# A change to a kernel

A Trainium2 kernel in Tile for eight cores. Each change is traced through the code before it is run; then its result is given, and at the end why.

## The inputs

From the reference program:

~~~python
kernel_name = 'mk_xattn_seq_d2_seqx_r4_04096b'
~~~

The reference program's inputs, by name, type and shape, before any split over the cores:

~~~text
x: bfloat16 [32, 112, 320]
ctx_2048: bfloat16 [32, 375, 512]
fside_S_0: bfloat16 [112]
L0_xattn_Wq: bfloat16 [320, 320]
L0_xattn_Wk: bfloat16 [320, 512]
L0_xattn_Wv: bfloat16 [320, 512]
L0_xattn_Wk_ip: bfloat16 [320, 512]
L0_xattn_Wv_ip: bfloat16 [320, 512]
L0_xattn_Wo: bfloat16 [320, 320]
L0_xattn_bo: bfloat16 [320]
L1_xattn_W_q: bfloat16 [320, 320]
L1_xattn_W_k: bfloat16 [512, 320]
L1_xattn_W_v: bfloat16 [512, 320]
L1_xattn_W_k_ip: bfloat16 [512, 320]
L1_xattn_W_v_ip: bfloat16 [512, 320]
L1_xattn_W_out: bfloat16 [320, 320]
L1_xattn_b_out: bfloat16 [320]
~~~

## The kernel

This version passes the check below.

~~~python
import ml_dtypes
import numpy as np
from concourse import mybir
import concourse.bass as bass
F32 = mybir.dt.float32
BF = mybir.dt.bfloat16
AF = mybir.ActivationFunctionType
ALU = mybir.AluOpType
AX = mybir.AxisListType
SH = ("core_a", "core_b", "hbm")
NB, S, C, T, E, H = 4, 112, 320, 375, 512, 20
TXT0, TXT1 = 77, 371
KP = 400
OFF = (0, 128, 192)
ROWS0 = (128, 128, 119)
ROWS1 = (128, 128, 115)
LIM0 = (4.0 * 60.0) ** 2
LIM1 = (4.0 * 37.0) ** 2
C1 = 6.0
def input_shard_spec():
    return {"x": (SH, None, None), "ctx_2048": (SH, None, None)}
def _tables():
    p = np.arange(128)
    k = p % 32
    ident = np.eye(128)
    bones = (p[:, None] // 16 == p[None, :] // 16)
    b4 = ((k >= 16) & (k < 20)) * 1.0
    def strip(cols):
        t = np.zeros((128, 72))
        for c, v in cols.items():
            t[:, c] = v
        return t
    mt = (p < 77) * 1.0
    ss = [strip({31: mt, 32: 1 - mt}), strip({32: 1.0}), strip({31: 1.0, 39: 1.0}), strip({31: 1.0}), strip({31: b4})]
    c = np.arange(32)
    def sel(f):
        return np.concatenate([f(k[:, None], c[None, :], g) for g in range(5)], 1) * 1.0
    s0 = sel(lambda r, c, g: r == 2 * g + c // 16)
    s1 = sel(lambda r, c, g: ((r == g) & (c < 16)) | ((r == 8 + g) & (c >= 16) & (c < 20)))
    s4 = sel(lambda r, c, g: (r == g) & (c >= 16) & (c < 20))
    tb = np.concatenate([bones, ident] + ss + [s0, s1, s4], 1).astype(np.float32).astype(ml_dtypes.bfloat16)
    mA = (p // 16 % 2 == 0) * 1.0
    fl = np.where((k >= 8) & (k < 13), 1e-24, 1.0)
    tf = np.stack([mA, 1 - mA, mt, 1 - mt, 0.25 * b4, 0.5 * b4, fl], 1)
    return np.ascontiguousarray(tb), np.ascontiguousarray(tf.astype(np.float32))
def kernel(tc, ins, outs):
    nc = tc.nc
    out = outs[0]
    tb_np, tf_np = _tables()
    tb_d = nc.inline_tensor(tb_np)
    tf_d = nc.inline_tensor(tf_np)
    cx = ins["ctx_2048"][:, :, :].rearrange("b t c -> (b t) c")
    xf = ins["x"][:, :, :].rearrange("b t c -> (b t) c")
    pools = []
    def pool(name, bufs=1, psum=False):
        cm = tc.psum_pool(name=name, bufs=bufs) if psum else tc.sbuf_pool(name=name, bufs=bufs)
        pools.append(cm)
        return cm.__enter__()
    shr = pool("shr", 1)
    fix = pool("fix", 1)
    cst = pool("cst")
    wk = pool("wk", 2)
    vp = pool("vp", 2)
    pp = pool("pp", 16)
    kp0 = pool("kp0", 2)
    prp = pool("prp", 6)
    psc = pool("psc", 2, True)
    pacc = pool("pacc", 1, True)
    pgen = pool("pgen", 2, True)
    def ct(shape, dt, name):
        return cst.tile(shape, dt, name=name)
    tb = ct([128, tb_np.shape[1]], BF, "tb")
    tf = ct([128, tf_np.shape[1]], F32, "tf")
    bones, ident = tb[:, 0:128], tb[:, 128:256]
    def strip(i, first):
        o = 256 + 72 * i + 31 - first
        return tb[:, o:o + 32]
    def selm(i, g):
        o = 256 + 360 + 160 * i + 32 * g
        return tb[:, o:o + 32]
    def pair_tile(name):
        return shr.tile([128, 2, 4, C], BF, name=name, tag=name)
    def wT(t, src):
        nc.sync.dma_start_transpose(t, src[:, :])
        return t
    def sqT(name, src, rows):
        t = ct([128, 3, rows], BF, name)
        nc.sync.dma_start_transpose(t[:, 0:2, :], src[:, 0:256])
        nc.sync.dma_start_transpose(t[:, 2:3, :], src[:, 192:320])
        return t
    ctxT = ct([128, 4, 1536], BF, "ctxT")
    ctxE = ct([128, 4, 16], BF, "ctxE")
    nc.gpsimd.memset(ctxT[:, :, 1500:1536], 0.0)
    def ctx_piece(a, b):
        nc.sync.dma_start_transpose(ctxT[:, :, a:b], cx[a:b, :])
    def wload(t, src):
        nc.sync.dma_start(out=t, in_=src[:, :].rearrange("(k p) c -> p k c", p=128))
        return t
    e0, e1, e2, e3 = [pair_tile(f"e{i}") for i in range(4)]
    WkT = wT(e0[:, 0], ins["L0_xattn_Wk"])
    ctx_piece(0, 384)
    WkiT = wT(e0[:, 1], ins["L0_xattn_Wk_ip"])
    nc.scalar.dma_start(out=tb[:], in_=tb_d[:, :])
    nc.scalar.dma_start(out=tf[:], in_=tf_d[:, :])
    xT = sqT("xT", xf, 448)
    WqT = sqT("WqT", ins["L0_xattn_Wq"], C)
    WviT = wT(e1[:, 0], ins["L0_xattn_Wv_ip"])
    WvT = wT(e1[:, 1], ins["L0_xattn_Wv"])
    ctx_piece(384, 768)
    wo_n = ct([128, 3, C], BF, "wo_n")
    Wo = ins["L0_xattn_Wo"]
    nc.sync.dma_start(out=wo_n[:, 0:2, :], in_=Wo[0:256, :].rearrange("(k p) c -> p k c", p=128))
    nc.sync.dma_start(out=wo_n[0:64, 2, :], in_=Wo[256:320, :])
    bo = ct([128, 3], BF, "bo")
    for i in range(3):
        nc.scalar.dma_start(out=bo[:, i:i + 1], in_=ins["L0_xattn_bo"][OFF[i]:OFF[i] + 128].unsqueeze(1))
    ctx_piece(768, 1136)
    ctx_piece(1136, 1488)
    nc.sync.dma_start_transpose(ctxE[:], cx[1484:1500, :])
    nc.vector.tensor_copy(ctxT[:, :, 1488:1500], ctxE[:, :, 4:16])
    Wki1 = wload(e2[:, 0], ins["L1_xattn_W_k_ip"])
    Wk1 = wload(e2[:, 1], ins["L1_xattn_W_k"])
    Wv1 = wload(e3[:, 0], ins["L1_xattn_W_v"])
    Wvi1 = wload(e3[:, 1], ins["L1_xattn_W_v_ip"])
    Wq1 = ct([128, 3, C], BF, "Wq1")
    nc.sync.dma_start(out=Wq1[:, 0:2, :], in_=ins["L1_xattn_W_q"][0:256, :].rearrange("(k p) c -> p k c", p=128))
    nc.sync.dma_start(out=Wq1[:, 2, :], in_=ins["L1_xattn_W_q"][192:320, :])
    Wout = ct([128, 5, C], BF, "Wout")
    nc.gpsimd.memset(Wout[:], 0.0)
    for j in range(4):
        nc.sync.dma_start(
            out=Wout[32 * j:32 * j + 16, :, :],
            in_=ins["L1_xattn_W_out"][:, :].rearrange("(g j d) c -> j d g c", j=4, d=16)[j])
    bout = ct([1, C], BF, "bout")
    nc.sync.dma_start(out=bout[:], in_=ins["L1_xattn_b_out"][:].unsqueeze(0))
    mbc = ct([128, S], BF, "mbc")
    nc.sync.dma_start(out=mbc[:], in_=ins["fside_S_0"][:].unsqueeze(0).broadcast_to([128, S]))
    KT1 = ct([128, 3, NB, KP], BF, "KT1")
    nc.gpsimd.memset(KT1[:, :, :, T:KP], 0.0)
    V1 = ct([128, NB, 3, H, 32], BF, "V1")
    nc.gpsimd.memset(V1[:, :, :, :, 20:32], 0.0)
    U = ct([128, NB, 3, T + 1], BF, "U")
    xTb = ct([128, 3, 448], BF, "xTb")
    x1T = ct([128, 3, 448], BF, "x1T")
    WoT = ct([128, 5, C], BF, "WoT")
    q2 = [ct([128, 3, NB, 2, S], BF, f"q2_{l}") for l in range(2)]
    thr = [ct([128, NB, 3], F32, f"thr{l}") for l in range(2)]
    qmx = [ct([128, NB, 3], F32, f"qmx{l}") for l in range(2)]
    res = ct([S, NB, C], BF, "res")
    def gen():
        return pgen.tile([128, 512], F32, name="gen")
    cnt = [0]
    def evac(o, i, eng=None):
        if eng is None:
            cnt[0] += 1
            eng = "a" if cnt[0] % 2 else "v"
        if eng == "a":
            nc.scalar.activation(o, i, AF.Copy)
        else:
            nc.vector.tensor_copy(o, i)
    def kproj(dst, W, b, t0, t1, mc):
        g = gen()
        n = t1 - t0
        for kc in range(4):
            nc.tensor.matmul(g[:, 0:n], W[:, kc, OFF[mc]:OFF[mc] + 128], ctxT[:, kc, b * T + t0:b * T + t1],
                             start=kc == 0, stop=kc == 3)
        nc.vector.tensor_copy(dst[:, mc, t0:t1], g[:, 0:n])
    def kproj0(dst, b, mc):
        g = gen()
        for t0, t1, W in ((0, TXT0, WkT), (TXT0, T, WkiT)):
            for kc in range(4):
                nc.tensor.matmul(g[:, t0:t1], W[:, kc, OFF[mc]:OFF[mc] + 128], ctxT[:, kc, b * T + t0:b * T + t1],
                                 start=kc == 0, stop=kc == 3)
        nc.vector.tensor_copy(dst[:, mc, 0:T], g[:, 0:T])
    def vproj(W, b, tk):
        g = gen()
        for kc in range(4):
            a = b * T + tk * 128
            nc.tensor.matmul(g[:, 0:C], ctxT[:, kc, a:a + 128], W[:, kc, :], start=kc == 0, stop=kc == 3)
        return g[:, 0:C].rearrange("p (h d) -> p h d", h=H)
    def limits(l, b, K):
        m = wk.tile([128, 3], F32, name="mabs")
        nc.vector.tensor_reduce(m[:], K[:, :, 0:T], AX.X, ALU.max, apply_absolute_value=True)
        m2 = wk.tile([128, 4], BF, name="m2")
        nc.vector.tensor_tensor(m2[:, 0:3], m[:], m[:], ALU.mult)
        g = gen()
        nc.tensor.matmul(g[:, 0:3], bones, m2[:, 0:3], start=True, stop=True)
        r = thr[l][:, b, :]
        nc.vector.tensor_scalar(r, g[:, 0:3], (1.0 / LIM0, 1.0 / LIM1)[l], 1e-20, ALU.mult, ALU.add)
        nc.vector.reciprocal(r, r)
        return r
    def qproj(l, b, W, src, lim):
        g = gen()
        for mc in range(3):
            for kc in range(3):
                lo = 64 if kc == 2 else 0
                nc.tensor.matmul(g[:, mc * S:(mc + 1) * S], W[lo:128, kc, OFF[mc]:OFF[mc] + 128],
                                 src[lo:128, kc, b * S:(b + 1) * S], start=kc == 0, stop=kc == 2)
        gq = g[:, 0:3 * S]
        sq = wk.tile([128, 3 * S], BF, name="sq")
        nc.scalar.activation(sq[:], gq, AF.Square)
        qs = wk.tile([128, 3, 2, S], BF, name="qs")
        for e in range(2):
            nc.scalar.activation(qs[:, :, e, :], gq.rearrange("p (m s) -> p m s", m=3), AF.Copy, scale=tf[:, e:e + 1])
        qn = gen()
        nc.tensor.matmul(qn[:, 0:3 * S], bones, sq[:], start=True, stop=True)
        qv = qn[:, 0:3 * S].rearrange("p (m s) -> p m s", m=3)
        gt = wk.tile([128, 3, S], BF, name="gt")
        nc.vector.tensor_tensor(gt[:], qv, lim.unsqueeze(2).broadcast_to([128, 3, S]), ALU.is_le)
        nc.vector.tensor_tensor(q2[l][:, :, b], qs[:], gt[:].unsqueeze(2).broadcast_to([128, 3, 2, S]), ALU.mult)
        nc.vector.tensor_reduce(qmx[l][:, b, :], qv, AX.X, ALU.max)
    G_MC = (0, 0, 1, 1, 2)
    G_R = (0, 2, 0, 2, 2)
    GO = (0, 2, 1, 3, 4)
    class Scores:
        def __init__(self, l):
            self.l = l
        def pair(self, b, blks, K):
            ps = psc.tile([128, 2, 512], F32, name="ps")
            p = pp.tile([128, 2, 2, 224], BF, name="p")
            n = len(blks)
            for s, (g, tk) in enumerate(blks):
                mc, r0 = G_MC[g], G_R[g]
                for r in range(2):
                    lo = 32 * (r0 + r)
                    nc.tensor.matmul(ps[:, r, s * 224:(s + 1) * 224],
                                     K[lo:lo + 32, mc, tk * 128:(tk + 1) * 128],
                                     q2[self.l][lo:lo + 32, mc, b, :, :], start=True, stop=True)
            src = ps[:, :, 0:224 * n].rearrange("p r (s q) -> p s r q", s=n)
            if self.l:
                nc.scalar.activation(p[:, 0:n], src, AF.Exp, scale=0.25, bias=mC1[:])
            else:
                nc.scalar.activation(p[:, 0:n], src, AF.Exp, scale=0.25)
            return [(k, (p, s)) for s, k in enumerate(blks)]
    mC1 = ct([128, 1], F32, "mC1")
    nc.gpsimd.memset(mC1[:], -C1)
    def pv(acc, c0, blocks, rows, stat, first=None, **kw):
        for tk in range(3):
            p, s = blocks[tk]
            n = rows[tk]
            for j in range(4):
                st = tk == 0 if first is None else (first and tk == 0)
                nc.tensor.matmul(acc[32 * j:32 * j + 32, c0:c0 + S], stat(tk, j)[0:n],
                                 p[0:n, s, j // 2, (j % 2) * S:(j % 2 + 1) * S], start=st, stop=tk == 2,
                                 tile_position=(0, 32 * j), skip_group_check=first is not None)
    def spread(i, F, g, o):
        for j in range(4):
            nc.tensor.matmul(o[32 * j:32 * j + 32], selm(i, g)[32 * j:32 * j + 32], F[32 * j:32 * j + 32, :],
                             start=True, stop=True, tile_position=(32 * j, 32 * j))
    def spread_mul(i, F, dst, other, dt=None):
        for g0, g1 in ((0, 4), (4, 5)):
            n = (g1 - g0) * S
            gx = gen()
            for g in range(g0, g1):
                spread(i, F, g, gx[:, (g - g0) * S:(g - g0 + 1) * S])
            nc.vector.tensor_tensor(dst[:, g0:g1, :], gx[:, 0:n].rearrange("p (g s) -> p g s", s=S), other[:, g0:g1, :], ALU.mult)
    GB = {0: 0, 2: 1, 1: 2, 3: 3}
    wo_e = shr.tile([128, 3, H, 2, 16], BF, name="wo_e", tag="big")
    nc.gpsimd.memset(wo_n[64:128, 2, :], 0.0)
    for cc in range(3):
        nc.gpsimd.tensor_copy(wo_e[:, cc], wo_n[:, cc].rearrange("p (h d) -> p h d", h=H).unsqueeze(2).broadcast_to([128, H, 2, 16]))
    for i in range(3):
        nc.gpsimd.tensor_scalar(xTb[:, i, :], xT[:, i, :], bo[:, i:i + 1], None, ALU.add)
    SEQ = [(0, 0), (0, 1), (0, 2), (2, 0), (2, 1), (2, 2), (1, 0), (1, 1), (1, 2), (3, 0), (3, 1), (3, 2),
           (4, 0), (4, 1), (4, 2)]
    class L0:
        def __init__(self, b):
            self.b = b
        def proj(self):
            b = self.b
            def k(mc):
                if mc == 0:
                    self.K = kp0.tile([128, 3, KP], BF, name="KT0")
                    nc.gpsimd.memset(self.K[:, :, T:KP], 0.0)
                kproj0(self.K, b, mc)
            def q():
                qproj(0, b, WqT, xT, limits(0, b, self.K))
            def v(i):
                if i == 0:
                    self.V = vp.tile([128, 3, H, 32], BF, name="V0")
                    nc.gpsimd.memset(self.V[:, 1:3, :, 0:16], 0.0)
                    nc.vector.tensor_scalar(self.V[:, 0, :, 0:16], vproj(WvT, b, 0), tf[:, 2:3], None, ALU.mult)
                elif i == 1:
                    nc.vector.tensor_scalar(self.V[:, 0, :, 16:32], vproj(WviT, b, 0), tf[:, 3:4], None, ALU.mult)
                else:
                    nc.vector.tensor_copy(self.V[:, i - 1, :, 16:32], vproj(WviT, b, i - 1))
            return [lambda i=i: k(i) for i in range(3)] + [q] + [lambda i=i: v(i) for i in range(4)]
        def steps(self):
            b = self.b
            d = {}
            def s(i):
                d.update(sc0.pair(b, SEQ[2 * i:2 * i + 2], self.K))
            def v(i):
                if i == 0:
                    self.A = pacc.tile([128, 512], F32, name="accA")
                    self.B = pacc.tile([128, 512], F32, name="accB")
                    self.pvs = wk.tile([128, 5, S], BF, name="pvs")
                g = GO[i]
                blk = [d[g, tk] for tk in range(3)]
                pv(self.B, S, blk, ROWS0, lambda tk, j: strip(0 if tk == 0 else 1, 2 * i), first=i == 0)
                if i == 4:
                    pv(self.B, 0, blk, ROWS0, lambda tk, j: self.V[:, tk, 4 * g + j, :], first=False)
                else:
                    pv(self.A, i * S, blk, ROWS0, lambda tk, j: self.V[:, tk, 4 * g + j, :])
            def e1():
                self.F = wk.tile([128, S], BF, name="F")
                zc = wk.tile([128, S], F32, name="zc")
                nc.vector.tensor_scalar(zc[:], self.B[:, S:2 * S], 1e-30, None, ALU.max)
                nc.scalar.activation(self.pvs[:, 0:4, :], self.A[:, 0:4 * S].rearrange("p (g s) -> p g s", s=S), AF.Copy)
                nc.scalar.activation(self.pvs[:, 4, :], self.B[:, 0:S], AF.Copy)
                nc.vector.reciprocal(zc[:], zc[:])
                nc.vector.tensor_copy(self.F[:], zc[:])
            def e2():
                self.o0 = wk.tile([128, 5, S], BF, name="o0")
                spread_mul(0, self.F, self.o0, self.pvs)
            def e3():
                gx = gen()
                for cc in range(3):
                    for i in range(5):
                        nc.tensor.matmul(gx[:, cc * S:(cc + 1) * S], WoT[:, GO[i], OFF[cc]:OFF[cc] + 128], self.o0[:, i, :],
                                         start=i == 0, stop=i == 4)
                nc.vector.tensor_tensor(x1T[:, :, b * S:(b + 1) * S], gx[:, 0:3 * S].rearrange("p (c s) -> p c s", c=3),
                                        xTb[:, :, b * S:(b + 1) * S], ALU.add)
            sl = [lambda i=i: s(i) for i in range(8)]
            vl = [lambda i=i: v(i) for i in range(5)]
            return sl, vl, [e1, e2, e3]
    def wo_prep():
        for g in range(5):
            t = pgen.tile([128, 1024], BF, name="gen")
            for cc in range(3):
                n = 64 if cc == 2 else 128
                nc.tensor.transpose(t[:, cc * 128:cc * 128 + n], wo_e[0:n, cc, 4 * g:4 * g + 4].rearrange("p h u d -> p (h u d)"),
                                    ident[0:n, 0:n])
            evac(WoT[:, g, :], t[:, 0:C])
    ctxS = ct([128, 4, NB, 4, 32], BF, "ctxS")
    Vip = ct([128, NB, C + 16], BF, "Vip")
    rn = ct([128, NB], F32, "rn")
    def ip_prep():
        nc.gpsimd.memset(ctxS[:], 0.0)
        sqS = shr.tile([128, 4, NB, 4, 32], BF, name="sqS", tag="big")
        nc.gpsimd.memset(sqS[:], 0.0)
        nc.gpsimd.memset(Vip[:, :, C:C + 16], 0.0)
        for kc in range(4):
            src = ctxT[:, kc, 0:1500].rearrange("p (b t) -> p b t", b=NB)[:, :, TXT1:T].unsqueeze(2).broadcast_to([128, NB, 4, 4])
            nc.gpsimd.tensor_copy(ctxS[:, kc, :, :, 16:20], src)
            nc.gpsimd.tensor_tensor(sqS[:, kc, :, :, 16:20], ctxS[:, kc, :, :, 16:20], ctxS[:, kc, :, :, 16:20], ALU.mult)
        gn = gen()
        for b in range(NB):
            for kc in range(4):
                nc.tensor.matmul(gn[:, b:b + 1], sqS[:, kc, b].rearrange("p j c -> p (j c)"), strip(3, 0)[:, 0:1],
                                 start=kc == 0, stop=kc == 3)
        nm = wk.tile([128, NB], F32, name="nm")
        nc.vector.tensor_scalar(nm[:], gn[:, 0:NB], 1e-24, None, ALU.max)
        nc.scalar.activation(nm[:], nm[:], AF.Sqrt)
        nc.vector.reciprocal(nm[:], nm[:])
        nc.vector.tensor_scalar(rn[:], nm[:], tf[:, 5:6], None, ALU.mult)
        for b in range(NB):
            g = gen()
            for kc in range(4):
                nc.tensor.matmul(g[:, 0:C], ctxS[:, kc, b].rearrange("p j c -> p (j c)"), Wvi1[:, kc, :], start=kc == 0, stop=kc == 3)
            evac(Vip[:, b, 0:C], g[:, 0:C])
    def l1_proj(b):
        def k(mc):
            kproj(KT1[:, :, b], Wk1, b, 0, TXT1, mc)
        def v(tk):
            nc.vector.tensor_copy(V1[:, b, tk, :, 0:16], vproj(Wv1, b, tk))
        def gram(k):
            g = gen()
            a = b * T + k * 128
            n = T - k * 128
            for kc in range(4):
                nc.tensor.matmul(g[:, 0:n], ctxT[:, kc, a:a + 128], ctxT[:, kc, a:a + n], start=kc == 0, stop=kc == 3)
            m = min(128, n)
            nc.vector.tensor_copy(U[:, b, k, k * 128:k * 128 + m], g[:, 0:m])
            if n > 128:
                nc.vector.tensor_scalar(U[:, b, k, (k + 1) * 128:T], g[:, 128:n], 2.0, None, ALU.mult)
            nc.gpsimd.tensor_scalar(V1[:, b, k, :, 16:20], U[:, b, k, TXT1:T].unsqueeze(1).broadcast_to([128, H, 4]),
                                    1.0 if k == 2 else 0.5, 1.0, ALU.mult, ALU.mult)
        return [lambda i=i: k(i) for i in range(3)] + [lambda i=i: v(i) for i in range(3)] + [lambda i=i: gram(i) for i in range(3)]
    def kip_proj():
        for mc in range(3):
            g = gen()
            for kc in range(4):
                nc.tensor.matmul(g[:, 0:16], Wki1[:, kc, OFF[mc]:OFF[mc] + 128],
                                 ctxT[:, kc, 0:1500].rearrange("p (b t) -> p b t", b=NB)[:, :, TXT1:T], start=kc == 0, stop=kc == 3)
            nc.vector.tensor_copy(KT1[:, mc, :, TXT1:T], g[:, 0:16].rearrange("p (b t) -> p b t", b=NB))
    class L1:
        def __init__(self, b):
            self.b = b
        def q(self):
            qproj(1, self.b, Wq1, x1T, limits(1, self.b, KT1[:, :, self.b]))
        def steps(self):
            b = self.b
            d = {}
            st = self
            def s(i):
                d.update(sc1.pair(b, SEQ[2 * i:2 * i + 2], KT1[:, :, b]))
            def v(i):
                if i == 0:
                    st.A = pacc.tile([128, 512], F32, name="accA")
                    st.B = pacc.tile([128, 512], F32, name="accB")
                    st.pvs = wk.tile([128, 5, S], BF, name="pvs")
                g = GO[i]
                blk = [d[g, tk] for tk in range(3)]
                pv(st.B, S, blk, ROWS1, lambda tk, j: strip(2, i), first=i == 0)
                if i == 4:
                    pv(st.B, 0, blk, ROWS1, lambda tk, j: V1[:, b, tk, 4 * g + j, :], first=False)
                else:
                    pv(st.A, i * S, blk, ROWS1, lambda tk, j: V1[:, b, tk, 4 * g + j, :])
            pr = {}
            def u(i, m):
                g = GO[i]
                n = ROWS1[m]
                up = gen()
                for k in range(m + 1):
                    p, sl = d[g, k]
                    kn = ROWS1[k]
                    nc.tensor.matmul(up[0:n, 0:448], U[0:kn, b, k, m * 128:m * 128 + n],
                                     p[0:kn, sl].rearrange("p r q -> p (r q)"), start=k == 0, stop=k == m)
                p, sl = d[g, m]
                t = prp.tile([128, 1, 2, 224], BF, name="pr")
                nc.vector.tensor_tensor(t[0:n, 0], up[0:n, 0:448].rearrange("p (r q) -> p r q", r=2), p[0:n, sl], ALU.mult)
                pr[i, m] = (t, 0)
            def n(i):
                pv(st.B, 2 * S, [pr[i, m] for m in range(3)], ROWS1, lambda tk, j: strip(3, 8 + i), first=False)
            def e1():
                zc = wk.tile([128, S], F32, name="zc")
                n2 = wk.tile([128, S], F32, name="n2")
                nc.vector.tensor_scalar(zc[:], st.B[:, S:2 * S], 1e-30, None, ALU.max)
                nc.scalar.activation(st.pvs[:, 0:4, :], st.A[:, 0:4 * S].rearrange("p (g s) -> p g s", s=S), AF.Copy)
                nc.scalar.activation(st.pvs[:, 4, :], st.B[:, 0:S], AF.Copy)
                nc.vector.reciprocal(zc[:], zc[:])
                nc.vector.tensor_tensor(n2[:], st.B[:, 2 * S:3 * S], zc[:], ALU.mult)
                nc.vector.tensor_tensor(n2[:], n2[:], zc[:], ALU.mult)
                nc.vector.tensor_scalar(n2[:], n2[:], tf[:, 6:7], None, ALU.max)
                nc.scalar.activation(n2[:], n2[:], AF.Sqrt)
                nc.vector.reciprocal(n2[:], n2[:])
                st.F = wk.tile([128, S], BF, name="F")
                nc.vector.tensor_tensor(st.F[:], n2[:], zc[:], ALU.mult)
            def e2():
                st.ob = wk.tile([128, 5, S], BF, name="ob")
                spread_mul(1, st.F, st.ob, st.pvs)
                st.sr = wk.tile([128, 5, S], BF, name="sr")
                nc.gpsimd.tensor_scalar(st.sr[:], st.ob[:], rn[:, b:b + 1], 1.0, ALU.mult, ALU.mult)
            def e3():
                fu = wk.tile([128, 5, S], BF, name="fu")
                for i0, i1 in ((0, 2), (2, 5)):
                    gx = gen()
                    for i in range(i0, i1):
                        mc, r0 = G_MC[GO[i]], G_R[GO[i]]
                        for j in range(4):
                            lo = 32 * (r0 + j // 2)
                            nc.tensor.matmul(gx[32 * j:32 * j + 32, (i - i0) * S:(i - i0 + 1) * S], KT1[lo:lo + 32, mc, b, TXT1 - 16:TXT1 + 16],
                                             q2[1][lo:lo + 32, mc, b, j % 2, :], start=True, stop=True, tile_position=(lo, 32 * j))
                    n = (i1 - i0) * S
                    nc.vector.scalar_tensor_tensor(fu[:, i0:i1, :].rearrange("p g s -> p (g s)"), gx[:, 0:n], tf[:, 4:5],
                                                   st.sr[:, i0:i1, :].rearrange("p g s -> p (g s)"), ALU.mult, ALU.add)
                st.pe = wk.tile([128, 5, S], BF, name="pe")
                nc.scalar.activation(st.pe[:], fu[:], AF.Exp)
            def e4():
                z4 = gen()
                for g in range(5):
                    for j in range(4):
                        nc.tensor.matmul(z4[32 * j:32 * j + 32, 0:S], strip(4, g)[32 * j:32 * j + 32], st.pe[32 * j:32 * j + 32, g, :],
                                         start=g == 0, stop=g == 4, tile_position=(32 * j, 32 * j))
                z4s = wk.tile([128, S], F32, name="z4s")
                nc.vector.tensor_scalar(z4s[:], z4[:, 0:S], 1e-30, None, ALU.max)
                nc.vector.reciprocal(z4s[:], z4s[:])
                st.F4 = wk.tile([128, S], BF, name="F4")
                nc.vector.tensor_tensor(st.F4[:], z4s[:], mbc[:], ALU.mult)
            def e5():
                st.pn = wk.tile([128, 5, S], BF, name="pn")
                spread_mul(2, st.F4, st.pn, st.pe)
                st.o1 = wk.tile([128, 5, S], BF, name="o1")
                for g0, g1 in ((0, 4), (4, 5)):
                    gi = gen()
                    for g in range(g0, g1):
                        for j in range(4):
                            h = 4 * GO[g] + j
                            nc.tensor.matmul(gi[32 * j:32 * j + 32, (g - g0) * S:(g - g0 + 1) * S], Vip[32 * j:32 * j + 32, b, 16 * h:16 * h + 32],
                                             st.pn[32 * j:32 * j + 32, g, :], start=True, stop=True, tile_position=(32 * j, 32 * j))
                    n = (g1 - g0) * S
                    nc.vector.tensor_tensor(st.o1[:, g0:g1, :], gi[:, 0:n].rearrange("p (g s) -> p g s", s=S), st.ob[:, g0:g1, :], ALU.add)
            def e6():
                go = gen()
                ov = go[0:S, 0:C]
                for g in range(5):
                    nc.tensor.matmul(ov, st.o1[:, g, :], Wout[:, GO[g], :], start=g == 0, stop=False, skip_group_check=True)
                nc.tensor.matmul(ov, one_row[:], bout[:], start=False, stop=False, skip_group_check=True)
                for kc in range(3):
                    lo = 64 if kc == 2 else 0
                    w = 64 if kc == 2 else 128
                    nc.tensor.matmul(go[0:S, kc * 128:kc * 128 + w], x1T[lo:128, kc, b * S:(b + 1) * S], ident[lo:128, lo:128],
                                     start=False, stop=kc == 2, skip_group_check=True)
                nc.scalar.activation(res[:, b, :], ov, AF.Copy)
            sl = [lambda i=i: s(i) for i in range(8)]
            vl = [lambda i=i: v(i) for i in range(5)]
            ul = [[lambda i=i, m=m: u(i, m) for m in range(3)] for i in range(5)]
            nl = [lambda i=i: n(i) for i in range(5)]
            return sl, vl, ul, nl, [e1, e2, e3, e4, e5, e6]
    one_row = ct([1, S], BF, "one_row")
    nc.gpsimd.memset(one_row[:], 1.0)
    sc0, sc1 = Scores(0), Scores(1)
    def merge(main, fill):
        k = 0
        for i, f in enumerate(main):
            f()
            while k < len(fill) and (k + 1) * len(main) <= (i + 1) * len(fill):
                fill[k]()
                k += 1
        for f in fill[k:]:
            f()
    l0 = [L0(b) for b in range(NB)]
    l1 = [L1(b) for b in range(NB)]
    for f in l0[0].proj():
        f()
    tail = []
    for b in range(NB):
        sl, vl, el = l0[b].steps()
        main = sl[0:2] + tail[0:2] + sl[2:3] + tail[2:3] + vl[0:1] + sl[3:4] + tail[3:] + vl[1:2] + sl[4:6] + vl[2:3] + sl[6:7] + vl[3:4] + sl[7:8]
        tail = vl[4:5] + el
        fill = []
        if b == 0:
            fill += [wo_prep]
        if b + 1 < NB:
            fill += l0[b + 1].proj()
        if b == 1:
            fill += [kip_proj]
        if b >= 1:
            fill += l1_proj(b - 1)
        if b == 2:
            fill += [ip_prep]
        if b == 3:
            fill += l1_proj(3) + [l1[0].q, l1[1].q]
        merge(main, fill)
    flag_i = fix.tile([1, 1], mybir.dt.int32, name="flag_i")
    allf = fix.tile([1, 8, 16], BF, name="allf")
    myf = fix.tile([1, 16], BF, name="myf")
    def flags():
        fl = wk.tile([128, 2, NB, 3], F32, name="fl")
        for l in range(2):
            nc.vector.tensor_tensor(fl[:, l], qmx[l][:], thr[l][:], ALU.is_gt)
        fr = wk.tile([128, 1], F32, name="fr")
        nc.vector.tensor_reduce(fr[:], fl[:].rearrange("p l b m -> p (l b m)"), AX.X, ALU.max)
        fb = wk.tile([128, 1], BF, name="fb")
        nc.vector.tensor_copy(fb[:], fr[:])
        g = gen()
        nc.tensor.matmul(g[0:1, 0:128], fb[:], ident, start=True, stop=True)
        nc.vector.tensor_reduce(fr[0:1], g[0:1, 0:128], AX.X, ALU.max)
        nc.vector.tensor_copy(myf[:], fr[0:1].broadcast_to([1, 16]))
    def flags_send():
        with tc.collective(replica_groups=[list(range(8))], shared_outs=[allf[:]], sems=1) as cc:
            (recv,) = cc.sems
            cc.remote_dma_broadcast_einops(allf[:], myf[:], remote_sem=recv, repeat="R p f -> S p R f")
            cc.wait_inc(recv, 16, acquire=[allf[:]])
        fr = wk.tile([1, 1], F32, name="fs")
        nc.vector.tensor_reduce(fr[:], allf[:].rearrange("p r f -> p (r f)"), AX.X, ALU.max)
        nc.vector.tensor_copy(flag_i[:], fr[:])
    tail = tail + [l1[2].q, l1[3].q, flags]
    for b in range(NB):
        sl, vl, ul, nl, el = l1[b].steps()
        t = tail + [None] * 8
        main = [sl[0], sl[1], t[0], sl[2], t[1], vl[0]] + ul[0] + [t[2], sl[3], vl[1]] + ul[1] + [nl[0], t[3], sl[4], sl[5], vl[2]] + ul[2] + \
            [nl[1], t[4], sl[6], vl[3]] + ul[3] + [nl[2], t[5], sl[7], t[6], vl[4]] + [nl[3]]
        for f in main:
            if f:
                f()
        tail = [lambda u=u: [f() for f in u] for u in [ul[4] + [nl[4]]]] + el
    for f in tail:
        f()
    every = [shr.tile([S, 8, C], BF, name=f"every{b}", tag=f"e{b}") for b in range(NB)]
    def send(src, b):
        with tc.collective(replica_groups=[list(range(8))], shared_outs=[every[b][:]], sems=1) as cc:
            (recv,) = cc.sems
            cc.remote_dma_broadcast_einops(every[b][:], src[:, b, :], remote_sem=recv, repeat="R p f -> S p R f")
            cc.wait_inc(recv, 16, acquire=[every[b][:]])
        nc.sync.dma_start(out=out[:, :, :].rearrange("(r b) s c -> b s r c", b=NB)[b], in_=every[b][:])
    flags_send()
    for b in range(NB):
        send(res, b)
    for cm in reversed(pools[2:]):
        cm.__exit__(None, None, None)
    flag = nc.values_load(flag_i[0:1, 0:1], min_val=0, max_val=1)
    with tc.If(flag > 0):
        exact_path(tc, ins, send, tb_d, tf_d)
    for cm in reversed(pools[:2]):
        cm.__exit__(None, None, None)
def exact_path(tc, ins, send, tb_d, tf_d):
    nc = tc.nc
    pools = []
    def pool(name, bufs=1, psum=False):
        cm = tc.psum_pool(name=name, bufs=bufs) if psum else tc.sbuf_pool(name=name, bufs=bufs)
        pools.append(cm)
        return cm.__enter__()
    cst = pool("x_cst")
    wk = pool("x_wk", 2)
    ps = pool("x_ps", 2, True)
    def ct(shape, name, dt=BF):
        return cst.tile(shape, dt, name="x_" + name)
    def wt(shape, name, dt=BF):
        return wk.tile(shape, dt, name="x_" + name)
    def bank(name="x_g", dt=F32):
        return ps.tile([128, 512], F32, name=name) if dt == F32 else ps.tile([128, 1024], BF, name=name)
    ident = ct([128, 128], "ident")
    nc.sync.dma_start(out=ident[:], in_=tb_d[:, 128:256])
    ones = ct([1, S], "ones")
    nc.gpsimd.memset(ones[:], 1.0)
    mask = ct([S, 1], "mask")
    nc.sync.dma_start(out=mask[:], in_=ins["fside_S_0"][:].unsqueeze(1))
    mask32 = ct([S, 1], "mask32", F32)
    nc.vector.tensor_copy(mask32[:], mask[:])
    def chunks(n):
        return [(k, min(128, n - 128 * k)) for k in range((n + 127) // 128)]
    def load(t, src, n):
        for k, m in chunks(n):
            nc.sync.dma_start(out=t[0:m, k, :], in_=src[128 * k:128 * k + m, :])
        return t
    def transposed(dst, src, r, c):
        for kr, m in chunks(r):
            for kc, n in chunks(c):
                t = bank("x_t", BF)
                nc.tensor.transpose(t[0:n, 0:m], src[0:m, kr, kc * 128:kc * 128 + n], ident[0:m, 0:m])
                nc.vector.tensor_copy(dst[0:n, kc, kr * 128:kr * 128 + m], t[0:n, 0:m])
        return dst
    def w_t(name):
        r, c = ins[name].shape
        nat = wk.tile([128, 3, E], BF, name="x_nat")
        load(nat[:, :, 0:c], ins[name], r)
        return transposed(ct([128, (c + 127) // 128, r], name), nat, r, c)
    def w_n(name):
        r, c = ins[name].shape
        return load(ct([128, (r + 127) // 128, c], name), ins[name], r)
    def row(name):
        t = ct([1, C], name)
        nc.sync.dma_start(out=t[:], in_=ins[name][:].unsqueeze(0))
        return t
    P0, P1 = "L0_xattn_W", "L1_xattn_W_"
    W0 = {n: w_t(P0 + n) for n in ("q", "k", "v", "k_ip", "v_ip", "o")}
    W1 = {n: w_n(P1 + n) for n in ("q", "k", "v", "k_ip", "v_ip", "out")}
    bias = (row("L0_xattn_bo"), row("L1_xattn_b_out"))
    res = ct([S, NB, C], "res")
    def mm(o, lhs, rhs, n):
        cs = chunks(n)
        for k, m in cs:
            nc.tensor.matmul(o, lhs(k, m), rhs(k, m), start=k == 0, stop=k == cs[-1][0])
    def head(W, act, h, n, t0, t1, name):
        g = bank()
        mm(g[0:16, 0:t1 - t0], lambda k, m: W[0:m, k, 16 * h:16 * h + 16], lambda k, m: act[0:m, k, t0:t1], n)
        o = wt([16, T], name)
        nc.vector.tensor_copy(o[:, 0:t1 - t0], g[0:16, 0:t1 - t0])
        return o[:, 0:t1 - t0]
    def natural(W, actT, t0, t1, name):
        o = wt([128, 3, C], name)
        for k, m in chunks(t1 - t0):
            g = bank()
            mm(g[0:m, 0:C], lambda kc, mc: actT[0:mc, kc, t0 + 128 * k:t0 + 128 * k + m], lambda kc, mc: W[0:mc, kc, :], E)
            nc.vector.tensor_copy(o[0:m, k, :], g[0:m, 0:C])
        return o
    def softmax(s, n, scale):
        mx = wt([S, 1], "mx", F32)
        nc.vector.tensor_reduce(mx[:], s, AX.X, ALU.max)
        nc.vector.tensor_scalar(mx[:], mx[:], -scale, None, ALU.mult)
        e = wt([S, T], "e", F32)
        z = wt([S, 1], "z", F32)
        nc.scalar.activation(e[:, 0:n], s, AF.Exp, scale=scale, bias=mx[:], accum_out=z[:])
        nc.vector.reciprocal(z[:], z[:])
        p = wt([S, 1, 384], "p")
        nc.vector.tensor_scalar(p[:, 0, 0:n], e[:, 0:n], z[:], None, ALU.mult)
        return p, transposed(wt([128, 3, S], "pT"), p, S, n)
    def finish_layer(o, W, bias, resid, dst):
        ob = wt([128, 1, C], "ob")
        nc.vector.tensor_copy(ob[0:S, 0], o)
        oT = transposed(wt([128, 3, S], "oT"), ob, S, C)
        g = bank()
        for k, m in chunks(C):
            nc.tensor.matmul(g[0:S, 0:C], oT[0:m, k, :], W[0:m, k, :], start=k == 0, stop=False)
        nc.tensor.matmul(g[0:S, 0:C], ones[:], bias[:], start=False, stop=True)
        nc.vector.tensor_tensor(dst, g[0:S, 0:C], resid, ALU.add)
    for b in range(NB):
        xn = wt([128, 1, C], "xn")
        nc.sync.dma_start(out=xn[0:S, 0, :], in_=ins["x"][b, :, :])
        cn = wt([128, 3, E], "cn")
        load(cn, ins["ctx_2048"][b, :, :], T)
        cT = transposed(wt([128, 4, T], "cT"), cn, T, E)
        xT = transposed(wt([128, 3, S], "xT"), xn, S, C)
        sets = ((0, TXT0, "k", natural(W0["v"], cT, 0, TXT0, "va")), (TXT0, T, "k_ip", natural(W0["v_ip"], cT, TXT0, T, "vb")))
        o = bank("x_o")
        for h in range(H):
            q = head(W0["q"], xT, h, C, 0, S, "q")
            pts = []
            for t0, t1, kn, V in sets:
                k = head(W0[kn], cT, h, E, t0, t1, "k")
                g = bank()
                nc.tensor.matmul(g[0:S, 0:t1 - t0], q, k, start=True, stop=True)
                _, pT = softmax(g[0:S, 0:t1 - t0], t1 - t0, 0.25)
                pts += [(pT[0:m, c, :], V[0:m, c, 16 * h:16 * h + 16]) for c, m in chunks(t1 - t0)]
            for i, (p, V) in enumerate(pts):
                nc.tensor.matmul(o[0:S, 16 * h:16 * h + 16], p, V, start=i == 0, stop=i == len(pts) - 1)
        x1 = wt([128, 1, C], "x1")
        finish_layer(o[0:S, 0:C], W0["o"], bias[0], xn[0:S, 0, :], x1[0:S, 0, :])
        xT = transposed(wt([128, 3, S], "xT"), x1, S, C)
        V = natural(W1["v"], cT, 0, TXT1, "va")
        Vi = natural(W1["v_ip"], cT, TXT1, T, "vb")
        ipn = wt([128, 1, E], "ipn")
        nc.sync.dma_start(out=ipn[0:4, 0, :], in_=ins["ctx_2048"][b, TXT1:T, :])
        sq = wt([S, E], "sq", F32)
        n2 = wt([S, 1], "n2", F32)
        nc.scalar.activation(sq[0:4], ipn[0:4, 0], AF.Square, accum_out=n2[0:4])
        nc.scalar.activation(n2[0:4], n2[0:4], AF.Sqrt)
        nc.vector.tensor_scalar(n2[0:4], n2[0:4], 1e-12, None, ALU.max)
        nc.vector.reciprocal(n2[0:4], n2[0:4])
        nc.vector.tensor_scalar(ipn[0:4, 0], ipn[0:4, 0], n2[0:4], None, ALU.mult)
        ipT = transposed(wt([128, 4, 4], "ipT"), ipn, 4, E)
        G = wt([128, 3, 4], "G")
        for c, m in chunks(TXT1):
            g = bank()
            mm(g[0:m, 0:4], lambda kc, mc: cT[0:mc, kc, 128 * c:128 * c + m], lambda kc, mc: ipT[0:mc, kc, :], E)
            nc.vector.tensor_copy(G[0:m, c, :], g[0:m, 0:4])
        o = bank("x_o")
        for h in range(H):
            q = head(W1["q"], xT, h, C, 0, S, "q")
            k = head(W1["k"], cT, h, E, 0, TXT1, "k")
            ki = head(W1["k_ip"], cT, h, E, TXT1, T, "ki")
            g = bank()
            nc.tensor.matmul(g[0:S, 0:TXT1], q, k, start=True, stop=True)
            _, pT = softmax(g[0:S, 0:TXT1], TXT1, 0.25)
            qs = bank()
            mm(qs[0:S, 0:E], lambda c, m: pT[0:m, c, :], lambda c, m: cn[0:m, c, :], TXT1)
            sq = wt([S, E], "sq", F32)
            n2 = wt([S, 1], "n2", F32)
            nc.scalar.activation(sq[:], qs[0:S, 0:E], AF.Square, accum_out=n2[:])
            nc.scalar.activation(n2[:], n2[:], AF.Sqrt)
            nc.vector.tensor_scalar(n2[:], n2[:], 1e-12, None, ALU.max)
            nc.vector.reciprocal(n2[:], n2[:])
            nc.vector.tensor_scalar(n2[:], n2[:], 2.0, None, ALU.mult)
            g = bank()
            mm(g[0:S, 0:4], lambda c, m: pT[0:m, c, :], lambda c, m: G[0:m, c, :], TXT1)
            g2 = bank()
            nc.tensor.matmul(g2[0:S, 0:4], q, ki, start=True, stop=True)
            fu = wt([S, 4], "fu", F32)
            nc.vector.tensor_scalar(fu[:], g[0:S, 0:4], n2[:], None, ALU.mult)
            nc.vector.tensor_tensor(fu[:], fu[:], g2[0:S, 0:4], ALU.add)
            pi, _ = softmax(fu[:], 4, 0.25)
            nc.vector.tensor_scalar(pi[:, 0, 0:4], pi[:, 0, 0:4], mask32[:], None, ALU.mult)
            piT = transposed(wt([128, 1, S], "piT"), pi, S, 4)
            pts = [(pT[0:m, c, :], V[0:m, c, 16 * h:16 * h + 16]) for c, m in chunks(TXT1)] + [(piT[0:4, 0, :], Vi[0:4, 0, 16 * h:16 * h + 16])]
            for i, (p, v) in enumerate(pts):
                nc.tensor.matmul(o[0:S, 16 * h:16 * h + 16], p, v, start=i == 0, stop=i == len(pts) - 1)
        finish_layer(o[0:S, 0:C], W1["out"], bias[1], x1[0:S, 0, :], res[:, b, :])
    for b in range(NB):
        send(res, b)
    for cm in reversed(pools):
        cm.__exit__(None, None, None)
~~~

## The check

Each version is built for the chip and then run in the instruction-level simulator with its race detector on. The run must end, and the outputs must be finite and agree with the reference within bounds. A version can fail by a data race, a semaphore race, a deadlock, NaN or inf, wrong values, a read of memory that it has not written, or a refusal by the build. The simulator fills memory that was never written with NaN and refuses most reads of bytes that still belong to an earlier tile. Tile gives a tile its slot at its first write; tiles of one tag take their slots in the order in which the code first writes them, while other ready work may be reordered; a deadlock over slots is found when the kernel is built.

## Change 1, to the kernel above

~~~diff
--- before.py
+++ after.py
@@ -7,6 +7,7 @@
 AF = mybir.ActivationFunctionType
 ALU = mybir.AluOpType
 AX = mybir.AxisListType
+I32 = mybir.dt.int32
 SH = ("core_a", "core_b", "hbm")
 NB, S, C, T, E, H = 4, 112, 320, 375, 512, 20
 TXT0, TXT1 = 77, 371
@@ -40,8 +41,8 @@
     s4 = sel(lambda r, c, g: (r == g) & (c >= 16) & (c < 20))
     tb = np.concatenate([bones, ident] + ss + [s0, s1, s4], 1).astype(np.float32).astype(ml_dtypes.bfloat16)
     mA = (p // 16 % 2 == 0) * 1.0
-    fl = np.where((k >= 8) & (k < 13), 1e-24, 1.0)
-    tf = np.stack([mA, 1 - mA, mt, 1 - mt, 0.25 * b4, 0.5 * b4, fl], 1)
+    fl = np.where((k >= 8) & (k < 13), 1e-12, 1.0)
+    tf = np.stack([mA, 1 - mA, mt, 1 - mt, 0.25 * b4, b4, fl], 1)
     return np.ascontiguousarray(tb), np.ascontiguousarray(tf.astype(np.float32))
 def kernel(tc, ins, outs):
     nc = tc.nc
@@ -254,7 +255,16 @@
             for g in range(g0, g1):
                 spread(i, F, g, gx[:, (g - g0) * S:(g - g0 + 1) * S])
             nc.vector.tensor_tensor(dst[:, g0:g1, :], gx[:, 0:n].rearrange("p (g s) -> p g s", s=S), other[:, g0:g1, :], ALU.mult)
-    GB = {0: 0, 2: 1, 1: 2, 3: 3}
+    def rsqrt(x, out, name):
+        shp = list(x.shape)
+        y = wk.tile(shp, F32, name=name + "y")
+        t = wk.tile(shp, F32, name=name + "t")
+        nc.vector.tensor_scalar(y[:].bitcast(I32), x.bitcast(I32), 1, None, ALU.arith_shift_right)
+        nc.vector.tensor_scalar(y[:].bitcast(I32), y[:].bitcast(I32), -1, 0x5F3759DF, ALU.mult, ALU.add)
+        for o in (y[:], out):
+            nc.vector.scalar_tensor_tensor(t[:], x, -0.5, y[:], ALU.mult, ALU.mult)
+            nc.vector.tensor_tensor(t[:], t[:], y[:], ALU.mult)
+            nc.vector.scalar_tensor_tensor(o, t[:], 1.5, y[:], ALU.add, ALU.mult)
     wo_e = shr.tile([128, 3, H, 2, 16], BF, name="wo_e", tag="big")
     nc.gpsimd.memset(wo_n[64:128, 2, :], 0.0)
     for cc in range(3):
@@ -281,9 +291,9 @@
                     nc.gpsimd.memset(self.V[:, 1:3, :, 0:16], 0.0)
                     nc.vector.tensor_scalar(self.V[:, 0, :, 0:16], vproj(WvT, b, 0), tf[:, 2:3], None, ALU.mult)
                 elif i == 1:
-                    nc.vector.tensor_scalar(self.V[:, 0, :, 16:32], vproj(WviT, b, 0), tf[:, 3:4], None, ALU.mult)
+                    nc.scalar.activation(self.V[:, 0, :, 16:32], vproj(WviT, b, 0), AF.Copy, scale=tf[:, 3:4])
                 else:
-                    nc.vector.tensor_copy(self.V[:, i - 1, :, 16:32], vproj(WviT, b, i - 1))
+                    nc.scalar.activation(self.V[:, i - 1, :, 16:32], vproj(WviT, b, i - 1), AF.Copy)
             return [lambda i=i: k(i) for i in range(3)] + [q] + [lambda i=i: v(i) for i in range(4)]
         def steps(self):
             b = self.b
@@ -334,26 +344,26 @@
             evac(WoT[:, g, :], t[:, 0:C])
     ctxS = ct([128, 4, NB, 4, 32], BF, "ctxS")
     Vip = ct([128, NB, C + 16], BF, "Vip")
-    rn = ct([128, NB], F32, "rn")
+    rn = ct([128, 2, NB * 4], F32, "rn")
+    def rn_prep():
+        sqS = wk.tile([128, 4, NB, 4], BF, name="sqS")
+        ipc = ctxT[:, :, 0:1500].rearrange("p k (b t) -> p k b t", b=NB)[:, :, :, TXT1:T]
+        nc.vector.tensor_tensor(sqS[:], ipc, ipc, ALU.mult)
+        gn = gen()
+        for kc in range(4):
+            nc.tensor.matmul(gn[:, 0:16], ones128[:], sqS[:, kc].rearrange("p b t -> p (b t)"), start=kc == 0, stop=kc == 3)
+        nm = wk.tile([128, 16], F32, name="nm")
+        nc.vector.tensor_scalar(nm[:], gn[:, 0:16], 1e-24, None, ALU.max)
+        nr = wk.tile([128, 16], F32, name="nr")
+        rsqrt(nm[:], nr[:], "nm")
+        for i in range(2):
+            nc.vector.tensor_scalar(rn[:, i], nr[:], (0.25, 0.5)[i], None, ALU.mult)
     def ip_prep():
         nc.gpsimd.memset(ctxS[:], 0.0)
-        sqS = shr.tile([128, 4, NB, 4, 32], BF, name="sqS", tag="big")
-        nc.gpsimd.memset(sqS[:], 0.0)
         nc.gpsimd.memset(Vip[:, :, C:C + 16], 0.0)
         for kc in range(4):
             src = ctxT[:, kc, 0:1500].rearrange("p (b t) -> p b t", b=NB)[:, :, TXT1:T].unsqueeze(2).broadcast_to([128, NB, 4, 4])
             nc.gpsimd.tensor_copy(ctxS[:, kc, :, :, 16:20], src)
-            nc.gpsimd.tensor_tensor(sqS[:, kc, :, :, 16:20], ctxS[:, kc, :, :, 16:20], ctxS[:, kc, :, :, 16:20], ALU.mult)
-        gn = gen()
-        for b in range(NB):
-            for kc in range(4):
-                nc.tensor.matmul(gn[:, b:b + 1], sqS[:, kc, b].rearrange("p j c -> p (j c)"), strip(3, 0)[:, 0:1],
-                                 start=kc == 0, stop=kc == 3)
-        nm = wk.tile([128, NB], F32, name="nm")
-        nc.vector.tensor_scalar(nm[:], gn[:, 0:NB], 1e-24, None, ALU.max)
-        nc.scalar.activation(nm[:], nm[:], AF.Sqrt)
-        nc.vector.reciprocal(nm[:], nm[:])
-        nc.vector.tensor_scalar(rn[:], nm[:], tf[:, 5:6], None, ALU.mult)
         for b in range(NB):
             g = gen()
             for kc in range(4):
@@ -363,7 +373,7 @@
         def k(mc):
             kproj(KT1[:, :, b], Wk1, b, 0, TXT1, mc)
         def v(tk):
-            nc.vector.tensor_copy(V1[:, b, tk, :, 0:16], vproj(Wv1, b, tk))
+            nc.scalar.activation(V1[:, b, tk, :, 0:16], vproj(Wv1, b, tk), AF.Copy)
         def gram(k):
             g = gen()
             a = b * T + k * 128
@@ -374,8 +384,8 @@
             nc.vector.tensor_copy(U[:, b, k, k * 128:k * 128 + m], g[:, 0:m])
             if n > 128:
                 nc.vector.tensor_scalar(U[:, b, k, (k + 1) * 128:T], g[:, 128:n], 2.0, None, ALU.mult)
-            nc.gpsimd.tensor_scalar(V1[:, b, k, :, 16:20], U[:, b, k, TXT1:T].unsqueeze(1).broadcast_to([128, H, 4]),
-                                    1.0 if k == 2 else 0.5, 1.0, ALU.mult, ALU.mult)
+            nc.gpsimd.tensor_tensor(V1[:, b, k, :, 16:20], U[:, b, k, TXT1:T].unsqueeze(1).broadcast_to([128, H, 4]),
+                                    rn[:, 1 if k == 2 else 0, 4 * b:4 * b + 4].unsqueeze(1).broadcast_to([128, H, 4]), ALU.mult)
         return [lambda i=i: k(i) for i in range(3)] + [lambda i=i: v(i) for i in range(3)] + [lambda i=i: gram(i) for i in range(3)]
     def kip_proj():
         for mc in range(3):
@@ -424,24 +434,16 @@
             def n(i):
                 pv(st.B, 2 * S, [pr[i, m] for m in range(3)], ROWS1, lambda tk, j: strip(3, 8 + i), first=False)
             def e1():
-                zc = wk.tile([128, S], F32, name="zc")
-                n2 = wk.tile([128, S], F32, name="n2")
-                nc.vector.tensor_scalar(zc[:], st.B[:, S:2 * S], 1e-30, None, ALU.max)
+                zz = wk.tile([128, S], F32, name="zz")
+                nc.scalar.activation(zz[:], st.B[:, S:2 * S], AF.Square, scale=tf[:, 6:7])
+                nc.vector.tensor_tensor(zz[:], st.B[:, 2 * S:3 * S], zz[:], ALU.max)
                 nc.scalar.activation(st.pvs[:, 0:4, :], st.A[:, 0:4 * S].rearrange("p (g s) -> p g s", s=S), AF.Copy)
                 nc.scalar.activation(st.pvs[:, 4, :], st.B[:, 0:S], AF.Copy)
-                nc.vector.reciprocal(zc[:], zc[:])
-                nc.vector.tensor_tensor(n2[:], st.B[:, 2 * S:3 * S], zc[:], ALU.mult)
-                nc.vector.tensor_tensor(n2[:], n2[:], zc[:], ALU.mult)
-                nc.vector.tensor_scalar(n2[:], n2[:], tf[:, 6:7], None, ALU.max)
-                nc.scalar.activation(n2[:], n2[:], AF.Sqrt)
-                nc.vector.reciprocal(n2[:], n2[:])
                 st.F = wk.tile([128, S], BF, name="F")
-                nc.vector.tensor_tensor(st.F[:], n2[:], zc[:], ALU.mult)
+                rsqrt(zz[:], st.F[:], "zr")
             def e2():
                 st.ob = wk.tile([128, 5, S], BF, name="ob")
                 spread_mul(1, st.F, st.ob, st.pvs)
-                st.sr = wk.tile([128, 5, S], BF, name="sr")
-                nc.gpsimd.tensor_scalar(st.sr[:], st.ob[:], rn[:, b:b + 1], 1.0, ALU.mult, ALU.mult)
             def e3():
                 fu = wk.tile([128, 5, S], BF, name="fu")
                 for i0, i1 in ((0, 2), (2, 5)):
@@ -454,9 +456,9 @@
                                              q2[1][lo:lo + 32, mc, b, j % 2, :], start=True, stop=True, tile_position=(lo, 32 * j))
                     n = (i1 - i0) * S
                     nc.vector.scalar_tensor_tensor(fu[:, i0:i1, :].rearrange("p g s -> p (g s)"), gx[:, 0:n], tf[:, 4:5],
-                                                   st.sr[:, i0:i1, :].rearrange("p g s -> p (g s)"), ALU.mult, ALU.add)
+                                                   st.ob[:, i0:i1, :].rearrange("p g s -> p (g s)"), ALU.mult, ALU.add)
                 st.pe = wk.tile([128, 5, S], BF, name="pe")
-                nc.scalar.activation(st.pe[:], fu[:], AF.Exp)
+                nc.scalar.activation(st.pe[:], fu[:], AF.Exp, scale=tf[:, 5:6])
             def e4():
                 z4 = gen()
                 for g in range(5):
@@ -498,6 +500,8 @@
             ul = [[lambda i=i, m=m: u(i, m) for m in range(3)] for i in range(5)]
             nl = [lambda i=i: n(i) for i in range(5)]
             return sl, vl, ul, nl, [e1, e2, e3, e4, e5, e6]
+    ones128 = ct([128, 128], BF, "ones128")
+    nc.gpsimd.memset(ones128[:], 1.0)
     one_row = ct([1, S], BF, "one_row")
     nc.gpsimd.memset(one_row[:], 1.0)
     sc0, sc1 = Scores(0), Scores(1)
@@ -514,25 +518,6 @@
     l1 = [L1(b) for b in range(NB)]
     for f in l0[0].proj():
         f()
-    tail = []
-    for b in range(NB):
-        sl, vl, el = l0[b].steps()
-        main = sl[0:2] + tail[0:2] + sl[2:3] + tail[2:3] + vl[0:1] + sl[3:4] + tail[3:] + vl[1:2] + sl[4:6] + vl[2:3] + sl[6:7] + vl[3:4] + sl[7:8]
-        tail = vl[4:5] + el
-        fill = []
-        if b == 0:
-            fill += [wo_prep]
-        if b + 1 < NB:
-            fill += l0[b + 1].proj()
-        if b == 1:
-            fill += [kip_proj]
-        if b >= 1:
-            fill += l1_proj(b - 1)
-        if b == 2:
-            fill += [ip_prep]
-        if b == 3:
-            fill += l1_proj(3) + [l1[0].q, l1[1].q]
-        merge(main, fill)
     flag_i = fix.tile([1, 1], mybir.dt.int32, name="flag_i")
     allf = fix.tile([1, 8, 16], BF, name="allf")
     myf = fix.tile([1, 16], BF, name="myf")
@@ -556,16 +541,29 @@
         fr = wk.tile([1, 1], F32, name="fs")
         nc.vector.tensor_reduce(fr[:], allf[:].rearrange("p r f -> p (r f)"), AX.X, ALU.max)
         nc.vector.tensor_copy(flag_i[:], fr[:])
-    tail = tail + [l1[2].q, l1[3].q, flags]
-    for b in range(NB):
-        sl, vl, ul, nl, el = l1[b].steps()
-        t = tail + [None] * 8
-        main = [sl[0], sl[1], t[0], sl[2], t[1], vl[0]] + ul[0] + [t[2], sl[3], vl[1]] + ul[1] + [nl[0], t[3], sl[4], sl[5], vl[2]] + ul[2] + \
-            [nl[1], t[4], sl[6], vl[3]] + ul[3] + [nl[2], t[5], sl[7], t[6], vl[4]] + [nl[3]]
-        for f in main:
-            if f:
-                f()
-        tail = [lambda u=u: [f() for f in u] for u in [ul[4] + [nl[4]]]] + el
+    fills = {
+        (0, 0): [wo_prep] + l0[1].proj() + [rn_prep],
+        (0, 1): [kip_proj] + l1_proj(0) + [l1[0].q, ip_prep],
+        (1, 0): l0[2].proj(),
+        (0, 2): l1_proj(1) + [l1[1].q],
+        (1, 1): l0[3].proj(),
+        (0, 3): l1_proj(2) + [l1[2].q],
+        (1, 2): l1_proj(3) + [l1[3].q, flags],
+        (1, 3): [],
+    }
+    tail = []
+    for l, b in ((0, 0), (0, 1), (1, 0), (0, 2), (1, 1), (0, 3), (1, 2), (1, 3)):
+        t = tail + [None] * (8 - len(tail))
+        if l == 0:
+            sl, vl, el = l0[b].steps()
+            main = [sl[0], sl[1], t[0], t[1], sl[2], t[2], vl[0], sl[3], t[3], vl[1], sl[4], t[4], sl[5], t[5], vl[2], sl[6], t[6], vl[3], sl[7]]
+            tail = [vl[4]] + el
+        else:
+            sl, vl, ul, nl, el = l1[b].steps()
+            main = [sl[0], sl[1], t[0], t[1], sl[2], t[2], vl[0]] + ul[0] + [t[3], sl[3], vl[1]] + ul[1] + [nl[0], t[4], sl[4], sl[5], vl[2]] + ul[2] + \
+                [nl[1], t[5], sl[6], vl[3]] + ul[3] + [nl[2], t[6], sl[7], vl[4]] + [nl[3]]
+            tail = [lambda u=ul[4] + [nl[4]]: [f() for f in u]] + el
+        merge([f for f in main if f], fills[l, b])
     for f in tail:
         f()
     every = [shr.tile([S, 8, C], BF, name=f"every{b}", tag=f"e{b}") for b in range(NB)]
~~~

### Trace

1. The hunks, in the diff's order.
- `I32` is added.
- `fl` takes 1e-12 for 1e-24, and `tf` column 5 becomes `b4`.
- `GB` goes and `rsqrt` comes, with wk tags `nmy`, `nmt`, `zry`, `zrt`.
- The `V0` evacuations and the later `V1` one move to `nc.scalar`.
- `rn` becomes [128,2,16]. `rn_prep` writes it, and `sqS` leaves shr tag "big" for wk.
- `V1[..., 16:20]` becomes a gpsimd `tensor_tensor` with `rn`.
- L1 `e1` is rewritten; `sr` goes; `e3` adds `ob` and scales the Exp.
- `ones128` is added.
- The L0 and L1 loops become one interleaved loop with `fills`.

2. Names. `GB` has no other reader in the printed code. Old `tf[:, 5:6]` was read only by old `rn`; now only the Exp reads it. `ones128` is allocated and memset before `rn_prep` is called. `flags` is defined before `fills` names it. These close.

3. Is `rsqrt` sound? `y = x>>1`, then `-1*y + 0x5F3759DF`. The Trainium skill (vector engine) says integers are converted to fp32, exact only below 2^24. The constant 1597463007 therefore rounds to a multiple of 128, and y's bits are off by about a hundred in 2^23 per binade, a relative error near 1e-5 in a guess already off by 3.4 %. The shift itself is a raw-bit operation. Trip 1: t = -0.5·x·y, then t·y, then y = (t+1.5)·y, leaving about 0.17 %. Trip 2 reads `y[:]` and writes `out`, leaving about 5e-6. No operand is overwritten before its last read.

4. What of x = 0? Bits 0 give y ≈ 1.32e19; t = 0; y becomes 1.98e19, then 2.97e19. That is finite in bf16. Each read and write passes through a tile, so the same-engine dependencies are waited on by the framework.

5. L1 `e1` algebra. `strip(2, i)` puts the sum z at rows i and 8+i; `strip(3, 8+i)` puts n2 at row 8+i; both have 32 columns, so every row of columns S:2S and 2S:3S is written. Old: row i gave 1/z; row 8+i gave sqrt(z²/n2)/z = 1/sqrt(n2). New: zz = max(n2, (fl·z)²). Row i: n2 = 0, fl = 1, giving 1/z. Row 8+i: max(n2, 1e-24·z²), giving 1/sqrt(n2). The floor is the same, since (1e-12)² = 1e-24. Rows 5–7 and 13–31: zz = 0, F ≈ 3e19, and `s1` multiplies these by zero. Finite. The `max` takes one PSUM input, `st.B`, and one SBUF input, as the vector engine requires.

6. Scaling of the ip path. Old V1 rows 16:20 held U·0.5 for k<2 (U doubled off the diagonal block) or U·1 for k=2, and later `sr` = ob·0.5/norm. New: 0.25/norm for k<2, 0.5/norm for k=2, so `ob` already carries 0.5·cos. `e3`: 0.25·b4·gx + ob, matching the former sum on rows 16:20. Rows 0:16 now hold attention output in `fu`, but Exp has scale `b4` = 0 there, giving 1 as before. Rows 20:32 have V1 = 0.

7. `rn_prep` shapes. `ipc` is [128,4,4,4] with steps 1536, 375, 1: three free dims, the count the gate multiply in `qproj` needs with its zero step. Four matmuls with `ones128` accumulate 16 columns, b·4+t, on all 128 partitions. Slice `rn[:, x, 4*b:4*b+4]` for b=3 is 12:16. In range. `ctxT` columns 1496:1500 come from the `ctxE` copy issued earlier.

8. The gpsimd multiply reads bf16 `U` and fp32 `rn`, both SBUF, and writes bf16; no PSUM operand. For k=2, U columns 371:375 are within the written 256:375, on all 128 partitions. ACT writes V1 0:16, gpsimd 16:20, the early memset 20:32: disjoint. The scalar-engine evacuations read PSUM, which that engine may do.

9. Does the interleave read anything too early? (0,0): `rn_prep` is last in fill, before `l1_proj(0)` in (0,1). In (0,1) main has 16 entries and fill 12. `l1[0].q` is fill 10, called after main index 14; `t[3]` = l0[0].e3 is index 8, so x1T for b=0 exists. `WoT` was made in (0,0). l0[1].e3 runs in (1,0), before `l1[1].q` in (0,2). l0[2].e3 runs in (1,1), before `l1[2].q` in (0,3). Last: l0[3].e3 is main index 10 of 33 in (1,2), while `l1[3].q` needs i+1 ≥ 30. `flags` follows it, after all eight `qmx` slices. `Vip` is made in (0,1), and L1[0].e5 runs in (0,2).

10. Is a tail dropped? The L0 tail has 4 items, the L1 tail 7. Both `main` lists take t[0] to t[6]. After (1,3) the remaining tail runs in the final loop. An empty fill leaves `merge` harmless. Nothing is lost.

11. Slot deadlock, in code order.
- `accA`/`accB`, one slot each: in both mains, t[0] and t[1] (`vl[4]` or `ul[4]+nl[4]`, then `e1`, the last reader) precede `vl[0]`. Closed.
- `p`, 16 slots: 8 current plus at most 8 of the previous block.
- `KT0`, 2: K(2) in (1,0) follows the end of K(0); K(3) in (1,1) follows K(1).
- `V0`, 2: V(2) is allocated in (1,0), and V(0) was last read by t[0] of (0,1). V(3) comes in (1,1), and V(1) ended at t[0] of (1,0).
- `pr`, 6: ul0+ul1 = 6, nl0 frees 3, ul2, nl1, ul3, nl2, nl3; ul4 opens the next block.
- `gen`, 2: `qproj` holds two at most, after `limits` has finished with its own; no function keeps one across calls.
- wk `F`, `pvs`, `ob`: written and finished within one tail.

12. Accumulators. `start` is set only at `vl[0]`, tk 0, in each 32-row quadrant of B. The skill's zero region is the whole bank on those quadrants, so the later regions at 0:S and 2S:3S start by overwrite. `n(0)` follows `vl[1]`. The order is intact on the tensor engine.

13. Space. shr about 24.6 KB, cst 90, wk 27, p 28.7, the rest 18: about 188 KB against 208 KiB. The change adds a few hundred bytes net. PSUM stays at 4+2+2 = 8 banks.

14. Weighing. No ordering, slot or algebra fault was found. The riskiest new access is `rsqrt` on int32 views, closed by the fp32 rounding being tiny beside two Newton steps. The riskiest order is `l1[3].q` after `t[3]`, closed by index 10 against 29. The builder's treatment of the integer immediates remains a small doubt. The forecast is a pass.

Verdict before the run: it passes the check (chance of passing: 84 in 100).

### Result

The version passed the check.

## Why change 1 passed

A near version read memory that it had not written, or went out of bounds:

~~~text
concourse.bass_interp.WorkerFailure: Worker process crashed during simulation: 1 (exit code 1), 2 (exit code 1), 3 (exit code 1), 4 (exit code 1), 5 (exit code 1), 6 (exit code 1), 7 (exit code 1), 8 (exit code 1)
Worker 1 raised RuntimeError: Attempt to read data for sbuf tensor KT1_180 (id: 22) accessed memory that's partially uninitialized
(The other workers' errors are in this exception's `raised`, and on stderr.)
~~~

From that version to this one:

~~~diff
--- before.py
+++ after.py
@@ -545,8 +545,8 @@
         (0, 0): [wo_prep] + l0[1].proj() + [rn_prep],
         (0, 1): [kip_proj] + l1_proj(0) + [l1[0].q, ip_prep],
-        (1, 0): l0[2].proj() + [l1[1].q],
-        (0, 2): l1_proj(1),
-        (1, 1): l0[3].proj() + [l1[2].q],
-        (0, 3): l1_proj(2),
+        (1, 0): l0[2].proj(),
+        (0, 2): l1_proj(1) + [l1[1].q],
+        (1, 1): l0[3].proj(),
+        (0, 3): l1_proj(2) + [l1[2].q],
         (1, 2): l1_proj(3) + [l1[3].q, flags],
         (1, 3): [],
~~~

The near version broke in the order inside `fills`. `l1[b].q` calls `limits(1, self.b, KT1[:, :, self.b])`, whose reduce reads `K[:, :, 0:T]`. For one batch those 375 columns have two writers: `kproj` in `l1_proj(b)` writes 0:371, and `kip_proj` writes 371:375 for all batches in (0,1).

In the near version `l1[1].q` sat in (1,0), while `l1_proj(1)` came only in (0,2); `l1[2].q` likewise preceded `l1_proj(2)`. At that point batch 1 held only columns 371:375 and the memset of `T:KP`. That fits "sbuf tensor KT1_180 ... partially uninitialized". The message names no reader, but the two versions differ only in where `l1[1].q` and `l1[2].q` are called, and `limits` is the only place where a `q` reads `KT1`, so the read is this reduce.

A read traced before its writer has no dependency on it, so Tile cannot mend the order. This rule comes from the code and the framework's dependency tracking; the message shows the effect.

`(0, 2): l1_proj(1) + [l1[1].q]` and its (0,3) counterpart put writer before reader in one list, which `merge` calls in order. Batches 0 and 3 have the same form. The other input of `q`, `x1T`, is ready too: l0[1].e3 is in the tail run in (1,0), l0[2].e3 in (1,1). The passing pairing is shown in the simulator only; a chip run is not run.

The trace in hindsight. The forecast was right. Step 9 decided it, but only in part: for each `q` it checked `x1T`, and never asked who writes `KT1[:, :, b]` before `limits` reads it, which is what the near version broke. Its counts hold: 16 entries and 12 fills, index 14 against 8; 33 entries, index 29 against 10.

Step 13 is false in "shr about 24.6 KB": that is 20,480 + 4,096 with the old `sqS`; now tag "big" is `wo_e`, 3,840, so 24,320 bytes. Recounted, the pools come to about 189 KB, still well under 208 KiB.

Step 1 overstates one move: the `V0` evacuation for `i == 0` stays on `nc.vector`, and only the others go to `nc.scalar`.

The pass settles for the simulator the doubt in step 14 about integer immediates in `rsqrt`, and the slots in step 11.

To carry over. When work lists are interleaved anew, check for each moved consumer every tensor it reads, including those read inside a helper such as `limits`, and confirm that each writer is called earlier in code order.
